# A change to a kernel

A Trainium2 kernel in raw Bass. Each change is traced through the code before it is run; then its result is given, and at the end why.

## The inputs

From the reference program:

~~~python
kernel_name = 'mk_cond_resid_d1_seqx_r4_3d6235'
_drawn_inputs = setup_inputs
def setup_inputs(seed: int=0):
    np.random.seed(seed)
    _w = jnp.asarray
    def _rec_inputs():
        import jax
        import jax.numpy as jnp
        _rk = jax.random.key(seed)
        x = -0.000125 + 0.9999 * jax.random.normal(jax.random.fold_in(_rk, 1), (64, 64, 1024), jnp.float32)
        _lenS = 64 - jax.random.randint(jax.random.fold_in(_rk, 7), (64,), 0, max(1, 64 // 4) + 1, jnp.int32)
        _lenS2 = 64 - jax.random.randint(jax.random.fold_in(_rk, 8), (64,), 0, max(1, 64 // 4) + 1, jnp.int32)
        itok_B_3_7 = jax.random.randint(jax.random.fold_in(_rk, 11), (64,), 3, 8, jnp.int32)
        return (x, itok_B_3_7)
    x, itok_B_3_7 = _rec_inputs()
    def _L0_cond_setup():
        import jax, jax.numpy as jnp
        import numpy as np
        RANK = 16
        ALPHA = 16.0
        SCALING = ALPHA / RANK
        N_ADAPTERS = 8
        IN_F = 1024
        OUT_F = 1024
        BATCH = 4
        SEQ = 512
        key = jax.random.key(seed)
        kx, ka, kb, ki = jax.random.split(key, 4)
        x = jax.random.normal(kx, (BATCH, SEQ, IN_F), dtype=jnp.float32)
        A = jax.random.normal(ka, (N_ADAPTERS, OUT_F, RANK), dtype=jnp.float32) * 0.02
        B = jax.random.normal(kb, (N_ADAPTERS, RANK, IN_F), dtype=jnp.float32) * 0.02
        adapter_ids = jax.random.randint(ki, (BATCH,), 0, N_ADAPTERS, dtype=jnp.int32)
        return {'x': x, 'A': A, 'B': B, 'adapter_ids': adapter_ids}
    _L0_cond_all = _L0_cond_setup()
    _L0_cond_in = {k: v for k, v in _L0_cond_all.items() if k in ('A', 'B')}
    del _L0_cond_all
    return {'x': x, 'itok_B_3_7': itok_B_3_7, 'L0_cond_A': _L0_cond_in['A'], 'L0_cond_B': _L0_cond_in['B']}
def setup_inputs(seed=0):
    import zlib
    import numpy as np
    out = dict(_drawn_inputs(seed))
    spreads = {}
    factors = {}
    for name, (base, spread) in spreads.items():
        noise = np.random.default_rng([zlib.crc32(name.encode()), seed]).standard_normal(out[name].shape)
        drawn = base * np.exp(spread * noise) if base else spread * noise
        out[name] = jnp.asarray(drawn.astype(out[name].dtype))
    for name, factor in factors.items():
        out[name] = (out[name] * factor).astype(out[name].dtype)
    return out
~~~

## The kernel

This version passes the check below.

~~~python
from contextlib import ExitStack
import numpy as np
import concourse.bass as bass
from concourse import mybir
def lora_kernel(nc: bass.Bass, x: bass.AP, ids: bass.AP, a_in: bass.AP, b_in: bass.AP, out: bass.AP):
    F32, F32R, I32 = mybir.dt.float32, mybir.dt.float32r, mybir.dt.int32
    ALU = mybir.AluOpType
    SEQS, SEQ, D = x.shape
    ADAPTERS, RANK, _ = b_in.shape
    P = 128
    CHUNKS = D // P
    PER_TILE = P // SEQ
    DUO_SEQS = 2 * PER_TILE
    DUOS = SEQS // DUO_SEQS
    TILES = 2 * DUOS
    BANK = 512
    HALF = CHUNKS // 2
    HALVES = D // BANK
    J = BANK // P
    QUAD = 2 * RANK
    K_UP = 4 * RANK
    UNITS = 4
    B_UNITS = 2
    A_BANKS = 4
    A_BY_ACT = (5, 7)
    A_BY_DVE = (0, 1, 2, 3, 4, 6)
    B_HOME, A_HOME, PARTS_HOME = TILES - 1, TILES - 2, TILES - 6
    B_OWN = CHUNKS * RANK
    WARM_UPS = 21
    BLOCKS = P // ADAPTERS
    A_UNITS = 8
    QUARTERS = 4
    PER_QUARTER = A_UNITS * J // QUARTERS
    rows = x.rearrange("s t d -> (s t) d").rearrange("(n p) d -> p n d", p=P)
    out_rows = out.rearrange("s t d -> (s t) d").rearrange("(n p) d -> p n d", p=P)
    LOADS = [(0, 1), (1, 2), (2, 4)] + [(t, t + 4) for t in range(4, 24, 4)] + [(24, 26), (26, 30), (30, 32)]
    STORES = ([(t, t + 4) for t in range(0, 12, 4)] + [(t, t + 2) for t in range(12, 24, 2)]
              + [(t, t + 1) for t in range(24, TILES)])
    LOAD_OF = {tile: n for n, (first, end) in enumerate(LOADS) for tile in range(first, end)}
    ctx = ExitStack()
    with ctx:
        def sb(name, shape, dt=F32):
            return ctx.enter_context(nc.sbuf_tensor(name, shape, dt))
        def pb(name, shape):
            return ctx.enter_context(nc.psum_tensor(name, shape, F32))
        def sem(name):
            return ctx.enter_context(nc.semaphore(name))
        x_all = sb("x_all", [P, TILES, D])
        id_row = sb("id_row", [1, SEQS], I32)
        b_table = sb("b_table", [P, ADAPTERS * B_OWN])
        a_table = sb("a_table", [P, ADAPTERS * BANK], F32R)
        ident = sb("ident", [P, P])
        x_t = [sb(f"x_t{i}", [P, CHUNKS, 2, P]) for i in range(2)]
        b_duo = [sb(f"b_duo{i}", [P, DUO_SEQS, CHUNKS, QUAD]) for i in range(2)]
        bx_parts = [sb(f"bx_parts{i}", [P, DUO_SEQS, P], F32R) for i in range(2)]
        a_duo = [sb(f"a_duo{i}", [P, DUO_SEQS, BANK], F32R) for i in range(2)]
        b_nat = x_all[:, B_HOME, :]
        a_nat = x_all[:, A_HOME, :]
        a_parts = (x_all[:, PARTS_HOME:A_HOME, :].rearrange("p n d -> p (n d)")
                   .rearrange("p (l k) -> p l k", k=P))
        t_bank = [pb(f"t_bank{i}", [P, BANK]) for i in range(2)]
        bx_bank = [pb(f"bx_bank{i}", [P, BANK]) for i in range(2)]
        y_banks = [pb(f"y_banks{i}", [P, D]) for i in range(2)]
        ids_loaded = sem("ids_loaded")
        a_loaded = sem("a_loaded")
        b_loaded = sem("b_loaded")
        x_loaded = [sem(f"x_loaded{n}") for n in range(len(LOADS))]
        stored = sem("stored")
        ident_steps = sem("ident_steps")
        parts_zeroed = sem("parts_zeroed")
        a_high_done = sem("a_high_done")
        a_rest_done = sem("a_rest_done")
        t_filled = sem("t_filled")
        t_copied = sem("t_copied")
        a_filled = sem("a_filled")
        a_copied_act = sem("a_copied_act")
        a_copied_dve = sem("a_copied_dve")
        a_gathered = sem("a_gathered")
        b_gathered = sem("b_gathered")
        bx_done = sem("bx_done")
        high_done = sem("high_done")
        rest_done = sem("rest_done")
        parts_done = sem("parts_done")
        y_filled = sem("y_filled")
        y_drained = sem("y_drained")
        block = ctx.enter_context(nc.Block())
        def a_bank(a):
            half = a % A_BANKS // 2
            return y_banks[a % 2][:, half * BANK:(half + 1) * BANK]
        def a_raw(quarter):
            size = PER_QUARTER * HALVES
            raw = a_nat[:, quarter * size * RANK:(quarter + 1) * size * RANK].rearrange("p (o r) -> p o r", r=RANK)
            return raw.unsqueeze(2).to_broadcast([P, size, 2, RANK])
        def a_part(quarter, part):
            both = (a_parts[:, quarter * PER_QUARTER:(quarter + 1) * PER_QUARTER, :]
                    .rearrange("p l (h e t r) -> p (l h) e t r", h=HALVES, e=2, t=2))
            return both[:, :, :, part, :]
        def a_columns(u):
            return (a_table[:, :].rearrange("k (a b l) -> k a b l", a=ADAPTERS, b=BLOCKS)
                    [:, :, :, u * J:(u + 1) * J])
        def a_filled_columns(u):
            return a_bank(u).rearrange("k (l a b) -> k a b l", l=J, a=ADAPTERS)
        def own_tokens(duo, first_row, end_row):
            blocks = (bx_parts[duo % 2][first_row:end_row, :, :]
                      .rearrange("k (t s) (b n) -> k t (s b) n", t=2, b=PER_TILE))
            return blocks[:, :, 0::PER_TILE + 1, :]
        @block.sync
        def _(sp):
            sp.dma_start(a_nat, a_in.rearrange("a (b o) r -> (a b) (o r)", b=BLOCKS)).then_inc(a_loaded, 16)
            for n, (first, end) in enumerate(LOADS):
                if end > PARTS_HOME:
                    sp.wait_ge(a_filled, A_UNITS)
                sp.dma_start(x_all[:, first:end, :], rows[:, first:end, :]).then_inc(x_loaded[n], 16)
            for first, end in STORES:
                sp.wait_ge(y_drained, end)
                sp.dma_start(out_rows[:, first:end, :], x_all[:, first:end, :]).then_inc(stored, 16)
            sp.wait_ge(stored, 16 * len(STORES))
        @block.gpsimd
        def _(pool):
            nc.gpsimd.memset(ident[:, :], 0.0).then_inc(ident_steps, 1)
            pool.wait_ge(ident_steps, 1)
            nc.gpsimd.affine_select(out=ident[:, :], in_=ident[:, :], compare_op=ALU.not_equal, fill=1.0,
                                    base=0, pattern=[[-1, P]], channel_multiplier=1).then_inc(ident_steps, 1)
            for i in range(2):
                nc.gpsimd.memset(bx_parts[i][:, :, :].bitcast(F32), 0.0).then_inc(parts_zeroed, 1)
            pool.wait_ge(ids_loaded, 16)
            def adapters_of(duo):
                return nc.values_load_multi_w_load_instructions(
                    id_row[0:1, duo * DUO_SEQS:(duo + 1) * DUO_SEQS], engines=[pool.engine],
                    min_val=0, max_val=ADAPTERS - 1,
                    skip_runtime_bounds_check_because="the ids are indices of the adapters")[1]
            def gather_b(duo, adapters):
                if duo >= 2:
                    pool.wait_ge(bx_done, duo - 1)
                for k in range(DUO_SEQS):
                    last = nc.gpsimd.tensor_copy(b_duo[duo % 2][:, k, :, :].rearrange("p c (e r) -> p c e r", e=2),
                                                 b_table[:, bass.ds(adapters[k] * B_OWN, B_OWN)]
                                                 .rearrange("p (c r) -> p c r", c=CHUNKS).unsqueeze(2)
                                                 .to_broadcast([P, CHUNKS, 2, RANK]))
                last.then_inc(b_gathered, 1)
            def gather_a(duo, adapters):
                if duo >= 2:
                    pool.wait_ge(y_filled, 2 * (duo - 1))
                for k in range(DUO_SEQS):
                    last = nc.gpsimd.tensor_copy(a_duo[duo % 2][:, k, :],
                                                 a_table[:, bass.ds(adapters[k] * BANK, BANK)])
                last.then_inc(a_gathered, 1)
            pool.wait_ge(t_copied, B_UNITS)
            here = adapters_of(0)
            gather_b(0, here)
            for duo in range(DUOS):
                if duo + 1 < DUOS:
                    after = adapters_of(duo + 1)
                    gather_b(duo + 1, after)
                if duo == 0:
                    pool.wait_ge(a_copied_act, len(A_BY_ACT))
                    pool.wait_ge(a_copied_dve, len(A_BY_DVE))
                gather_a(duo, here)
                here = after
        @block.tensor
        def _(pe):
            pe.wait_ge(ident_steps, 2)
            for _ in range(WARM_UPS):
                nc.tensor.transpose(t_bank[0][:, 0:P], ident[:, :], ident[:, :])
            pe.wait_ge(b_loaded, 16)
            for unit in range(B_UNITS):
                for c in range(HALF):
                    last = nc.tensor.transpose(bx_bank[unit][:, c * P:(c + 1) * P],
                                               b_nat[:, (unit * HALF + c) * P:(unit * HALF + c + 1) * P], ident[:, :])
                last.then_inc(t_filled, 1)
            def a_unit(a):
                if a % 2 == 0:
                    pe.wait_ge(a_rest_done, a // 2 + 1)
                before = a - A_BANKS
                if before in A_BY_ACT:
                    pe.wait_ge(a_copied_act, A_BY_ACT.index(before) + 1)
                if before in A_BY_DVE:
                    pe.wait_ge(a_copied_dve, A_BY_DVE.index(before) + 1)
                for j in range(J):
                    last = nc.tensor.transpose(a_bank(a)[:, j * P:(j + 1) * P], a_parts[:, a * J + j, :], ident[:, :])
                last.then_inc(a_filled, 1)
            def transpose_unit(duo, unit):
                tile, half = unit // 2, unit % 2
                if unit == 0 or duo == 0 and half == 0:
                    pe.wait_ge(x_loaded[LOAD_OF[2 * duo + tile]], 16)
                if duo or unit >= 2:
                    pe.wait_ge(t_copied, B_UNITS + UNITS * duo + unit - 1)
                for c in range(HALF):
                    at = (half * HALF + c) * P
                    last = nc.tensor.transpose(t_bank[unit % 2][:, c * P:(c + 1) * P],
                                               x_all[:, 2 * duo + tile, at:at + P], ident[:, :])
                last.then_inc(t_filled, 1)
            def down(duo, first, end):
                if first == 0:
                    pe.wait_ge(b_gathered, duo + 1)
                pe.wait_ge(t_copied, B_UNITS + UNITS * duo + (3 if end <= HALF else 4))
                for c in range(first, end):
                    for k in range(DUO_SEQS):
                        tile, s = k // PER_TILE, k % PER_TILE
                        last = nc.tensor.matmul(bx_bank[duo % 2][k * QUAD:(k + 1) * QUAD, 0:SEQ],
                                                b_duo[duo % 2][:, k, c, :],
                                                x_t[duo % 2][:, c, tile, s * SEQ:(s + 1) * SEQ],
                                                start=(c == 0), stop=(c == CHUNKS - 1))
                if end == CHUNKS:
                    last.then_inc(bx_done, 1)
            def up(duo):
                pe.wait_ge(a_gathered, duo + 1)
                pe.wait_ge(parts_done, duo + 1)
                for tile in range(2):
                    if duo == 0:
                        pe.wait_ge(a_copied_act, len(A_BY_ACT))
                        pe.wait_ge(a_copied_dve, len(A_BY_DVE))
                    else:
                        pe.wait_ge(y_drained, 2 * (duo - 1) + tile + 1)
                    for s in range(PER_TILE):
                        for h in range(HALVES):
                            ranks = slice(h * K_UP, (h + 1) * K_UP)
                            k = tile * PER_TILE + s
                            last = nc.tensor.matmul(y_banks[tile][:, h * BANK:(h + 1) * BANK],
                                                    bx_parts[duo % 2][ranks, k, :], a_duo[duo % 2][ranks, k, :],
                                                    start=(s == 0), stop=(s == PER_TILE - 1))
                    last.then_inc(y_filled, 1)
            for a in range(A_BANKS):
                a_unit(a)
            transpose_unit(0, 0)
            transpose_unit(0, 1)
            a_unit(A_BANKS)
            a_unit(A_BANKS + 1)
            transpose_unit(0, 2)
            transpose_unit(0, 3)
            a_unit(A_BANKS + 2)
            a_unit(A_BANKS + 3)
            for duo in range(DUOS):
                if duo + 1 < DUOS:
                    transpose_unit(duo + 1, 0)
                    transpose_unit(duo + 1, 1)
                down(duo, 0, HALF)
                if duo + 1 < DUOS:
                    transpose_unit(duo + 1, 2)
                    transpose_unit(duo + 1, 3)
                down(duo, HALF, CHUNKS)
                if duo:
                    up(duo - 1)
            up(DUOS - 1)
        @block.scalar
        def _(act):
            act.dma_start(b_nat, b_in.rearrange("a r i -> (a r) i")).then_inc(b_loaded, 16)
            act.dma_start(id_row[:, :], ids.rearrange("(o s) -> o s", o=1)).then_inc(ids_loaded, 16)
            def double_parts(duo):
                act.wait_ge(rest_done, duo + 1)
                nc.scalar.copy(own_tokens(duo, K_UP, 2 * K_UP),
                               own_tokens(duo, 0, K_UP)).then_inc(parts_done, 1)
            for quarter in range(QUARTERS):
                if quarter == 0:
                    act.wait_ge(a_loaded, 16)
                nc.scalar.copy(a_part(quarter, 0).bitcast(F32R), a_raw(quarter)).then_inc(a_high_done, 1)
            for unit in range(B_UNITS):
                act.wait_ge(t_filled, unit + 1)
                nc.scalar.copy(
                    b_table[:, :].rearrange("p (a c r) -> p c a r", a=ADAPTERS, c=CHUNKS)
                    [:, unit * HALF:(unit + 1) * HALF],
                    bx_bank[unit][:, :].rearrange("p (c a r) -> p c a r", c=HALF, a=ADAPTERS)).then_inc(t_copied, 1)
            def copy_x(duo, unit):
                tile, half = unit // 2, unit % 2
                act.wait_ge(t_filled, B_UNITS + UNITS * duo + unit + 1)
                nc.scalar.copy(x_t[duo % 2][:, half * HALF:(half + 1) * HALF, tile, :],
                               t_bank[unit % 2][:, :].rearrange("p (c n) -> p c n", c=HALF)).then_inc(t_copied, 1)
            def copy_a(a):
                act.wait_ge(a_filled, a + 1)
                nc.scalar.copy(a_columns(a), a_filled_columns(a)).then_inc(a_copied_act, 1)
            def split_high(duo):
                act.wait_ge(bx_done, duo + 1)
                if duo < 2:
                    act.wait_ge(parts_zeroed, duo + 1)
                else:
                    act.wait_ge(y_filled, 2 * (duo - 1))
                for k in range(DUO_SEQS):
                    s = k % PER_TILE
                    last = nc.scalar.copy(bx_parts[duo % 2][0:QUAD, k, s * SEQ:(s + 1) * SEQ],
                                          bx_bank[duo % 2][k * QUAD:(k + 1) * QUAD, 0:SEQ])
                last.then_inc(high_done, 1)
            for unit in range(UNITS):
                copy_x(0, unit)
            for a in A_BY_ACT:
                copy_a(a)
            for duo in range(DUOS):
                if duo + 1 < DUOS:
                    copy_x(duo + 1, 0)
                    copy_x(duo + 1, 1)
                if duo:
                    double_parts(duo - 1)
                if duo + 1 < DUOS:
                    copy_x(duo + 1, 2)
                    copy_x(duo + 1, 3)
                split_high(duo)
            double_parts(DUOS - 1)
        @block.vector
        def _(dve):
            for quarter in range(QUARTERS):
                dve.wait_ge(a_high_done, quarter + 1)
                nc.vector.tensor_tensor(a_part(quarter, 1).bitcast(F32R), a_raw(quarter), a_part(quarter, 0),
                                        ALU.subtract).then_inc(a_rest_done, 1)
            for a in A_BY_DVE:
                dve.wait_ge(a_filled, a + 1)
                nc.vector.tensor_copy(a_columns(a), a_filled_columns(a)).then_inc(a_copied_dve, 1)
            def split_rest(duo):
                dve.wait_ge(high_done, duo + 1)
                for k in range(DUO_SEQS):
                    s = k % PER_TILE
                    cols = slice(s * SEQ, (s + 1) * SEQ)
                    last = nc.vector.tensor_tensor(bx_parts[duo % 2][QUAD:K_UP, k, cols],
                                                   bx_bank[duo % 2][k * QUAD:(k + 1) * QUAD, 0:SEQ],
                                                   bx_parts[duo % 2][0:QUAD, k, cols], ALU.subtract)
                last.then_inc(rest_done, 1)
            def add_x(duo, tile):
                dve.wait_ge(y_filled, 2 * duo + tile + 1)
                here = x_all[:, 2 * duo + tile, :].rearrange("n (o h) -> n h o", h=HALVES)
                product = y_banks[tile][:, :].rearrange("n (h o) -> n h o", h=HALVES)
                nc.vector.tensor_tensor(here, product, here, ALU.add).then_inc(y_drained, 1)
            split_rest(0)
            for duo in range(1, DUOS):
                add_x(duo - 1, 0)
                split_rest(duo)
                add_x(duo - 1, 1)
            add_x(DUOS - 1, 0)
            add_x(DUOS - 1, 1)
def kernel(x, itok_B_3_7, L0_cond_A, L0_cond_B):
    import concourse.bacc as bacc
    from concourse.bass_utils import run_bass_kernel_spmd
    nc = bacc.Bacc("TRN2", target_bir_lowering=False, num_devices=1)
    arrays, args = {}, []
    for name, a in (("x", x), ("ids", itok_B_3_7), ("A", L0_cond_A), ("B", L0_cond_B)):
        a = np.ascontiguousarray(a)
        arrays[f"in_{name}"] = a
        args.append(nc.dram_tensor(f"in_{name}", a.shape, mybir.dt.from_np(a.dtype), kind="ExternalInput").ap())
    out = nc.dram_tensor("out_y", x.shape, mybir.dt.float32, kind="ExternalOutput").ap()
    lora_kernel(nc, *args, out)
    return run_bass_kernel_spmd(nc, [arrays], core_ids=[0]).results[0]["out_y"]
~~~

## The check

Each version is built for the chip and then run in the instruction-level simulator with its race detector on. The run must end, and the outputs must be finite and agree with the reference within bounds. A version can fail by a data race, a semaphore race, a deadlock, NaN or inf, wrong values, a read of memory that it has not written, or a refusal by the build. The simulator fills memory that was never written with NaN and refuses most reads of bytes that still belong to an earlier tile.

## Change 1, to the kernel above

~~~diff
--- before.py
+++ after.py
@@ -22,18 +22,20 @@
     UNITS = 4
     B_UNITS = 2
     A_BANKS = 4
-    A_BY_ACT = (5, 7)
-    A_BY_DVE = (0, 1, 2, 3, 4, 6)
-    B_HOME, A_HOME, PARTS_HOME = TILES - 1, TILES - 2, TILES - 6
+    A_BY_ACT = (1, 3, 5)
+    A_BY_DVE = (0, 2, 4, 6, 7)
+    B_HOME, A_HOME, PARTS_HOME, TURNED_HOME = TILES - 1, TILES - 2, TILES - 4, TILES - 6
     B_OWN = CHUNKS * RANK
     WARM_UPS = 21
-    BLOCKS = P // ADAPTERS
-    A_UNITS = 8
-    QUARTERS = 4
-    PER_QUARTER = A_UNITS * J // QUARTERS
+    SQUARE = 2 * RANK
+    PAIRS = ADAPTERS // 2
+    PER_ROW = BANK // SQUARE
+    SPLITS = 2
+    PER_SPLIT = PAIRS // SPLITS
     rows = x.rearrange("s t d -> (s t) d").rearrange("(n p) d -> p n d", p=P)
     out_rows = out.rearrange("s t d -> (s t) d").rearrange("(n p) d -> p n d", p=P)
-    LOADS = [(0, 1), (1, 2), (2, 4)] + [(t, t + 4) for t in range(4, 24, 4)] + [(24, 26), (26, 30), (30, 32)]
+    LOADS = [(t, t + 1) for t in range(6)] + [(t, t + 2) for t in range(6, 12, 2)]
+    LOADS += [(t, t + 4) for t in range(12, 24, 4)] + [(24, 26), (26, 30), (30, 32)]
     STORES = ([(t, t + 4) for t in range(0, 12, 4)] + [(t, t + 2) for t in range(12, 24, 2)]
               + [(t, t + 1) for t in range(24, TILES)])
     LOAD_OF = {tile: n for n, (first, end) in enumerate(LOADS) for tile in range(first, end)}
@@ -50,14 +52,16 @@
         b_table = sb("b_table", [P, ADAPTERS * B_OWN])
         a_table = sb("a_table", [P, ADAPTERS * BANK], F32R)
         ident = sb("ident", [P, P])
+        twice = sb("twice", [P, P], F32R)
         x_t = [sb(f"x_t{i}", [P, CHUNKS, 2, P]) for i in range(2)]
         b_duo = [sb(f"b_duo{i}", [P, DUO_SEQS, CHUNKS, QUAD]) for i in range(2)]
         bx_parts = [sb(f"bx_parts{i}", [P, DUO_SEQS, P], F32R) for i in range(2)]
         a_duo = [sb(f"a_duo{i}", [P, DUO_SEQS, BANK], F32R) for i in range(2)]
         b_nat = x_all[:, B_HOME, :]
         a_nat = x_all[:, A_HOME, :]
-        a_parts = (x_all[:, PARTS_HOME:A_HOME, :].rearrange("p n d -> p (n d)")
-                   .rearrange("p (l k) -> p l k", k=P))
+        a_parts = x_all[:, PARTS_HOME:A_HOME, :].rearrange("p n d -> p (n d)")
+        a_turned = x_all[:, TURNED_HOME:PARTS_HOME, :].rearrange("p n d -> p (n d)")
+        a_rounded = a_duo[1]
         t_bank = [pb(f"t_bank{i}", [P, BANK]) for i in range(2)]
         bx_bank = [pb(f"bx_bank{i}", [P, BANK]) for i in range(2)]
         y_banks = [pb(f"y_banks{i}", [P, D]) for i in range(2)]
@@ -68,8 +72,12 @@
         stored = sem("stored")
         ident_steps = sem("ident_steps")
         parts_zeroed = sem("parts_zeroed")
+        twice_zeroed = sem("twice_zeroed")
+        twice_filled = sem("twice_filled")
         a_high_done = sem("a_high_done")
         a_rest_done = sem("a_rest_done")
+        a_turned_done = sem("a_turned_done")
+        a_rounded_done = sem("a_rounded_done")
         t_filled = sem("t_filled")
         t_copied = sem("t_copied")
         a_filled = sem("a_filled")
@@ -87,29 +95,30 @@
         def a_bank(a):
             half = a % A_BANKS // 2
             return y_banks[a % 2][:, half * BANK:(half + 1) * BANK]
-        def a_raw(quarter):
-            size = PER_QUARTER * HALVES
-            raw = a_nat[:, quarter * size * RANK:(quarter + 1) * size * RANK].rearrange("p (o r) -> p o r", r=RANK)
-            return raw.unsqueeze(2).to_broadcast([P, size, 2, RANK])
-        def a_part(quarter, part):
-            both = (a_parts[:, quarter * PER_QUARTER:(quarter + 1) * PER_QUARTER, :]
-                    .rearrange("p l (h e t r) -> p (l h) e t r", h=HALVES, e=2, t=2))
-            return both[:, :, :, part, :]
-        def a_columns(u):
-            return (a_table[:, :].rearrange("k (a b l) -> k a b l", a=ADAPTERS, b=BLOCKS)
-                    [:, :, :, u * J:(u + 1) * J])
-        def a_filled_columns(u):
-            return a_bank(u).rearrange("k (l a b) -> k a b l", l=J, a=ADAPTERS)
+        def a_raw(split):
+            size = PER_SPLIT * PER_ROW * RANK
+            return a_nat[:, split * size:(split + 1) * size].rearrange("p (l r) -> p l r", r=RANK)
+        def a_part(split, part):
+            size = PER_SPLIT * BANK
+            return (a_parts[:, split * size:(split + 1) * size]
+                    .rearrange("p (l t r) -> p l t r", t=2, r=RANK)[:, :, part, :])
+        def a_columns(a):
+            return a_table[:, a * BANK:(a + 1) * BANK].rearrange("k (i m) -> k m i", i=SQUARE)
+        def a_filled_columns(a):
+            return a_bank(a).rearrange("k (m i) -> k m i", i=SQUARE)
         def own_tokens(duo, first_row, end_row):
             blocks = (bx_parts[duo % 2][first_row:end_row, :, :]
                       .rearrange("k (t s) (b n) -> k t (s b) n", t=2, b=PER_TILE))
             return blocks[:, :, 0::PER_TILE + 1, :]
         @block.sync
         def _(sp):
-            sp.dma_start(a_nat, a_in.rearrange("a (b o) r -> (a b) (o r)", b=BLOCKS)).then_inc(a_loaded, 16)
+            sp.dma_start(a_nat.rearrange("p (j w) -> p j w", j=PAIRS),
+                         a_in.rearrange("a (b m) r -> (a b) (m r)", m=PER_ROW).rearrange("(j p) w -> p j w", j=PAIRS)
+                         ).then_inc(a_loaded, 16)
             for n, (first, end) in enumerate(LOADS):
-                if end > PARTS_HOME:
-                    sp.wait_ge(a_filled, A_UNITS)
+                if end > TURNED_HOME:
+                    sp.wait_ge(t_filled, B_UNITS)
+                    sp.wait_ge(a_rounded_done, PAIRS)
                 sp.dma_start(x_all[:, first:end, :], rows[:, first:end, :]).then_inc(x_loaded[n], 16)
             for first, end in STORES:
                 sp.wait_ge(y_drained, end)
@@ -123,12 +132,17 @@
                                     base=0, pattern=[[-1, P]], channel_multiplier=1).then_inc(ident_steps, 1)
             for i in range(2):
                 nc.gpsimd.memset(bx_parts[i][:, :, :].bitcast(F32), 0.0).then_inc(parts_zeroed, 1)
+            nc.gpsimd.memset(twice[:, :].bitcast(F32), 0.0).then_inc(twice_zeroed, 1)
             pool.wait_ge(ids_loaded, 16)
             def adapters_of(duo):
                 return nc.values_load_multi_w_load_instructions(
                     id_row[0:1, duo * DUO_SEQS:(duo + 1) * DUO_SEQS], engines=[pool.engine],
                     min_val=0, max_val=ADAPTERS - 1,
                     skip_runtime_bounds_check_because="the ids are indices of the adapters")[1]
+            def round_a(j):
+                pool.wait_ge(a_turned_done, j + 1)
+                nc.gpsimd.tensor_copy(a_rounded[:, j, :], a_turned[:, j * BANK:(j + 1) * BANK]
+                                      ).then_inc(a_rounded_done, 1)
             def gather_b(duo, adapters):
                 if duo >= 2:
                     pool.wait_ge(bx_done, duo - 1)
@@ -145,9 +159,12 @@
                     last = nc.gpsimd.tensor_copy(a_duo[duo % 2][:, k, :],
                                                  a_table[:, bass.ds(adapters[k] * BANK, BANK)])
                 last.then_inc(a_gathered, 1)
-            pool.wait_ge(t_copied, B_UNITS)
             here = adapters_of(0)
-            gather_b(0, here)
+            for j in range(PAIRS):
+                round_a(j)
+                if j == PAIRS // 2 - 1:
+                    pool.wait_ge(t_copied, B_UNITS)
+                    gather_b(0, here)
             for duo in range(DUOS):
                 if duo + 1 < DUOS:
                     after = adapters_of(duo + 1)
@@ -168,21 +185,25 @@
                     last = nc.tensor.transpose(bx_bank[unit][:, c * P:(c + 1) * P],
                                                b_nat[:, (unit * HALF + c) * P:(unit * HALF + c + 1) * P], ident[:, :])
                 last.then_inc(t_filled, 1)
-            def a_unit(a):
-                if a % 2 == 0:
-                    pe.wait_ge(a_rest_done, a // 2 + 1)
-                before = a - A_BANKS
-                if before in A_BY_ACT:
-                    pe.wait_ge(a_copied_act, A_BY_ACT.index(before) + 1)
-                if before in A_BY_DVE:
-                    pe.wait_ge(a_copied_dve, A_BY_DVE.index(before) + 1)
-                for j in range(J):
-                    last = nc.tensor.transpose(a_bank(a)[:, j * P:(j + 1) * P], a_parts[:, a * J + j, :], ident[:, :])
+            def a_pair(j):
+                pe.wait_ge(a_rounded_done, j + 1)
+                if j == 0:
+                    pe.wait_ge(twice_filled, PAIRS)
+                for e in range(2):
+                    before = 2 * j + e - A_BANKS
+                    if before in A_BY_ACT:
+                        pe.wait_ge(a_copied_act, A_BY_ACT.index(before) + 1)
+                    if before in A_BY_DVE:
+                        pe.wait_ge(a_copied_dve, A_BY_DVE.index(before) + 1)
+                    half = slice(e * K_UP, (e + 1) * K_UP)
+                    last = nc.tensor.matmul(a_bank(2 * j + e), twice[half, :], a_rounded[half, j, :],
+                                            start=True, stop=True)
                 last.then_inc(a_filled, 1)
             def transpose_unit(duo, unit):
                 tile, half = unit // 2, unit % 2
-                if unit == 0 or duo == 0 and half == 0:
-                    pe.wait_ge(x_loaded[LOAD_OF[2 * duo + tile]], 16)
+                load = LOAD_OF[2 * duo + tile]
+                if unit == 0 or half == 0 and load > LOAD_OF[2 * duo]:
+                    pe.wait_ge(x_loaded[load], 16)
                 if duo or unit >= 2:
                     pe.wait_ge(t_copied, B_UNITS + UNITS * duo + unit - 1)
                 for c in range(HALF):
@@ -220,24 +241,24 @@
                                                     bx_parts[duo % 2][ranks, k, :], a_duo[duo % 2][ranks, k, :],
                                                     start=(s == 0), stop=(s == PER_TILE - 1))
                     last.then_inc(y_filled, 1)
-            for a in range(A_BANKS):
-                a_unit(a)
             transpose_unit(0, 0)
             transpose_unit(0, 1)
-            a_unit(A_BANKS)
-            a_unit(A_BANKS + 1)
             transpose_unit(0, 2)
             transpose_unit(0, 3)
-            a_unit(A_BANKS + 2)
-            a_unit(A_BANKS + 3)
+            a_pair(0)
+            a_pair(1)
             for duo in range(DUOS):
                 if duo + 1 < DUOS:
                     transpose_unit(duo + 1, 0)
                     transpose_unit(duo + 1, 1)
                 down(duo, 0, HALF)
+                if duo == 0:
+                    a_pair(2)
                 if duo + 1 < DUOS:
                     transpose_unit(duo + 1, 2)
                     transpose_unit(duo + 1, 3)
+                if duo == 0:
+                    a_pair(3)
                 down(duo, HALF, CHUNKS)
                 if duo:
                     up(duo - 1)
@@ -250,10 +271,9 @@
                 act.wait_ge(rest_done, duo + 1)
                 nc.scalar.copy(own_tokens(duo, K_UP, 2 * K_UP),
                                own_tokens(duo, 0, K_UP)).then_inc(parts_done, 1)
-            for quarter in range(QUARTERS):
-                if quarter == 0:
-                    act.wait_ge(a_loaded, 16)
-                nc.scalar.copy(a_part(quarter, 0).bitcast(F32R), a_raw(quarter)).then_inc(a_high_done, 1)
+            act.wait_ge(a_loaded, 16)
+            for split in range(SPLITS):
+                nc.scalar.copy(a_part(split, 0).bitcast(F32R), a_raw(split)).then_inc(a_high_done, 1)
             for unit in range(B_UNITS):
                 act.wait_ge(t_filled, unit + 1)
                 nc.scalar.copy(
@@ -266,7 +286,7 @@
                 nc.scalar.copy(x_t[duo % 2][:, half * HALF:(half + 1) * HALF, tile, :],
                                t_bank[unit % 2][:, :].rearrange("p (c n) -> p c n", c=HALF)).then_inc(t_copied, 1)
             def copy_a(a):
-                act.wait_ge(a_filled, a + 1)
+                act.wait_ge(a_filled, a // 2 + 1)
                 nc.scalar.copy(a_columns(a), a_filled_columns(a)).then_inc(a_copied_act, 1)
             def split_high(duo):
                 act.wait_ge(bx_done, duo + 1)
@@ -281,27 +301,42 @@
                 last.then_inc(high_done, 1)
             for unit in range(UNITS):
                 copy_x(0, unit)
-            for a in A_BY_ACT:
-                copy_a(a)
+            copy_a(A_BY_ACT[0])
             for duo in range(DUOS):
                 if duo + 1 < DUOS:
                     copy_x(duo + 1, 0)
                     copy_x(duo + 1, 1)
+                if duo == 0:
+                    copy_a(A_BY_ACT[1])
                 if duo:
                     double_parts(duo - 1)
                 if duo + 1 < DUOS:
                     copy_x(duo + 1, 2)
                     copy_x(duo + 1, 3)
+                if duo == 0:
+                    copy_a(A_BY_ACT[2])
                 split_high(duo)
             double_parts(DUOS - 1)
         @block.vector
         def _(dve):
-            for quarter in range(QUARTERS):
-                dve.wait_ge(a_high_done, quarter + 1)
-                nc.vector.tensor_tensor(a_part(quarter, 1).bitcast(F32R), a_raw(quarter), a_part(quarter, 0),
+            for half in range(HALVES):
+                dve.wait_ge(twice_zeroed, 1)
+                dve.wait_ge(ident_steps, 2)
+                for e in range(2):
+                    quad = slice((2 * e + half) * SQUARE, (2 * e + half + 1) * SQUARE)
+                    nc.vector.tensor_copy(twice[quad, half * K_UP:(half + 1) * K_UP].rearrange("p (e k) -> p e k", e=2),
+                                          ident[quad, quad].unsqueeze(1).to_broadcast([SQUARE, 2, SQUARE])
+                                          ).then_inc(twice_filled, 1)
+            for split in range(SPLITS):
+                dve.wait_ge(a_high_done, split + 1)
+                nc.vector.tensor_tensor(a_part(split, 1).bitcast(F32R), a_raw(split), a_part(split, 0),
                                         ALU.subtract).then_inc(a_rest_done, 1)
+                dve.wait_ge(a_rest_done, split + 1)
+                for j in range(split * PER_SPLIT, (split + 1) * PER_SPLIT):
+                    columns = slice(j * BANK, (j + 1) * BANK)
+                    nc.vector.transpose(a_turned[:, columns], a_parts[:, columns]).then_inc(a_turned_done, 1)
             for a in A_BY_DVE:
-                dve.wait_ge(a_filled, a + 1)
+                dve.wait_ge(a_filled, a // 2 + 1)
                 nc.vector.tensor_copy(a_columns(a), a_filled_columns(a)).then_inc(a_copied_dve, 1)
             def split_rest(duo):
                 dve.wait_ge(high_done, duo + 1)
@@ -314,8 +349,8 @@
                 last.then_inc(rest_done, 1)
             def add_x(duo, tile):
                 dve.wait_ge(y_filled, 2 * duo + tile + 1)
-                here = x_all[:, 2 * duo + tile, :].rearrange("n (o h) -> n h o", h=HALVES)
-                product = y_banks[tile][:, :].rearrange("n (h o) -> n h o", h=HALVES)
+                here = x_all[:, 2 * duo + tile, :]
+                product = y_banks[tile][:, :]
                 nc.vector.tensor_tensor(here, product, here, ALU.add).then_inc(y_drained, 1)
             split_rest(0)
             for duo in range(1, DUOS):
~~~

### Trace

1. Inventory in diff order.
- Constants: A_BY_ACT = (1,3,5), A_BY_DVE = (0,2,4,6,7), PARTS_HOME = 28, TURNED_HOME = 26, SQUARE = 32, PAIRS = 4, PER_ROW = 16, SPLITS = 2, PER_SPLIT = 2. LOADS is re-cut.
- Buffers: `twice` is new, `a_parts` becomes tiles 28-29, `a_turned` tiles 26-27, `a_rounded = a_duo[1]`. Four semaphores are new.
- Helpers: `a_raw`, `a_part`, `a_columns`, `a_filled_columns` are re-indexed.
- SP: the A load has a new shape; late loads wait on `t_filled` and `a_rounded_done`.
- Pool: memset of `twice`, `round_a`, and a moved `t_copied` wait.
- PE: `a_pair` matmuls replace `a_unit` transposes; the load wait and the order change.
- ACT: two A copies, and `copy_a` spread through duo 0.
- DVE: fill of `twice`, two subtracts, four transposes; `add_x` loses the (o h) permutation.

2. Names and space. Removed names are BLOCKS, A_UNITS, QUARTERS and PER_QUARTER; their users (`a_columns`, `a_raw`, `a_part`, the SP A load and wait, the ACT and DVE quarter loops) are rewritten. J stays defined and is now unused. SBUF grows by 512 bytes to about 193.3 KiB per partition, far from about 208. PSUM is unchanged.

3. A load. The source becomes 512 rows (a, b) with b in 0..63 and 256 words (m, r). Row stride is 256 and adapter stride 64*256, so the merge is regular. Splitting into j=4, p=128 gives p = e*64 + b, adapter 2j+e, output o = 16b + m. The destination [128,4,256] fills tile 30 exactly, with partitions in dim 0.

4. Parts. `a_raw(0)` is columns 0..511 as [128,32,16]; `a_part(0, t)` covers columns 0..1023 as l=32, t=2, r=16. Shapes agree. Pair j thus owns columns 512j..512j+511, at 32m + 16t + r. Split 1 covers pairs 2 and 3. Both parts are written before the transpose, which reads every column of its pair, so nothing unwritten is read.

5. DVE transpose. The Trainium skill's VectorE page says the transpose works in independent 32×32 blocks. Then `a_turned[32q+i, 512j+32m+c] = a_parts[32q+c, 512j+32m+i]`, with i = 16t+r, b = 32(q%2)+c, e = q//2. Each 512-column slice is 16 whole blocks, with F32 on both sides. Could it read the same engine's subtract too early? `dve.wait_ge(a_rest_done, split + 1)` stands between them, and ACT's half came in through `a_high_done`.

6. `twice`. At half=0, quads are rows 0-31 (e=0) and 64-95 (e=1), columns 0-63. At half=1, rows 32-63 and 96-127, columns 64-127. Each gets two 32×32 identities; [32,2,32] matches on both sides. Zeros come from the Pool memset, waited by `twice_zeroed`; ident by `ident_steps` 2. Four increments meet `twice_filled >= PAIRS` = 4. Input and output start in the same quadrant.

7. Does the matmul give the table's row layout? For e, K is rows 64e..64e+63. Output row 64h + 32e' + k equals a_rounded[(2e+h)*32 + k, j, :], so row (h, e', t, r), column 32m+c, holds A[2j+e, 512h+16c+m, r] in part t. `a_columns` sends bank column m*32+i to table column i*16+m, giving 16c+m = o-512h. The old rows were also (h e t r), matching the rows of `bx_parts`: 0-31 high, 32-63 rest, 64-127 doubled. The half meaning changed from o%2 to o//512. `up` writes half h at h*BANK, and the new `add_x` adds `y_banks[tile][:, :]` straight to `x_all`, so both permutations went together. Values agree.

8. Precision and legality. High and rest are rounded on their F32R write, and Pool's copy writes `a_rounded` as F32R. Multiplying by 1.0 and adding zeros changes nothing. Both operands are F32R, start at partition 0 or 64, N=512 fills one bank, M=128. All 64 K rows are finite, so no 0*NaN arises.

9. PSUM banks. Adapters 0..3 use (y0,h0), (y1,h0), (y0,h1), (y1,h1), and 4..7 repeat them. `a_pair(0)` and `a_pair(1)` meet fresh banks. `a_pair(2)`: before = 0 and 1, waiting dve>=1, act>=1. `a_pair(3)`: before = 2 and 3, dve>=2, act>=2. Those indices match the copy orders. The two row tiles of a pair write different banks. The single `a_filled` sits on the second matmul; the skill's TensorE page says matmuls complete in program order, so a//2+1 covers both: adapters 6 and 7 wait for 4.

10. Can the alias `a_rounded = a_duo[1]` be overwritten early? `gather_a(1)` has no `y_filled` wait since duo < 2. Before `gather_a(0)`, Pool waits `a_copied_act` 3 and `a_copied_dve` 5. The fifth DVE copy is adapter 7, which waited `a_filled` 4, hence all matmuls on `a_rounded` had finished. The alias is safe, and `gather_a(0)` uses the other buffer.

11. Late loads. (24,26) has end 26, not above TURNED_HOME, and touches no scratch. (26,30) and (30,32) wait. `a_rounded_done` 4 implies four turned slices read and `a_turned_done` 4, hence all reads of `a_parts`, both subtracts and both ACT reads of `a_nat`. `b_nat` in tile 31 is covered by `sp.wait_ge(t_filled, B_UNITS)`, the first two increments being the B transposes. A `t_filled` wait met only by one in-order engine is no semaphore race.

12. x waits. Duo 0 waits loads 0 and 1, duo 1 loads 2 and 3, duo 2 loads 4 and 5. Duo 3 has tiles 6,7 in load 6, waited at unit 0; duo 7 rewaits load 9; duo 13 waits (26,30); duo 15 waits (30,32). Every tile is covered, also for `add_x` through `y_filled`.

13. Deadlock walk.
- ACT: A copies, B copies (t_copied 2), x copies 0..3 (6), copy_a(1) on a_filled 1, x copies (8), copy_a(3) on a_filled 2, x copies (10), copy_a(5) on a_filled 3, split_high(0).
- PE: B transposes, T(0,0..3), pairs 0 and 1, T(1,0) on 5, T(1,1) on 6, down on b_gathered 1, pair 2 on act 1, T(1,2) on 7, T(1,3) on 8, pair 3 on act 2 and dve 2, down to the end.
- T(1,2) needs copy_x(1,0), behind copy_a(1), which needs only pair 0. Pair 3 needs copy_a(3), ahead of copy_x(1,2). copy_a(5) needs pair 2, already issued.
- Pool: round 0, 1, then `t_copied` 2 and gather_b(0), round 2, 3. The B copies need nothing from Pool beyond ident. DVE's transposes precede its `a_filled` waits. No cycle.

14. down(0) reuses `bx_bank[0]` after the B copy: its `t_copied` >= 5 covers this. down(2) follows up(0), which waited `parts_done` 1, unchanged. up(0) waits both full copy counts, 3 and 5, before writing y banks.

15. Weighing. No fault was found in layout, counts or order. The riskiest new access is `gather_a(1)` over `a_rounded`, closed by `pool.wait_ge(a_copied_dve, len(A_BY_DVE))`. What remains is the builder's acceptance of the fp32 block transpose and the small F32R fills, where no printed rule speaks against them. The forecast is a pass.

Verdict before the run: it passes the check (chance of passing: 88 in 100).

### Result

The version passed the check. It also gave the right result on a Trainium2 chip.

## Why change 1 passed

A near version failed with a data race:

~~~text
RaceCondition: Single-core race (core 0)
READ(x_all) without proper synchronization with prior op WRITE(x_all) that updates x_loaded3 to 16, but this READ only waited on x_loaded3 >= 0. The prior op is SDMA packets on HWDGE queue of SP (qSPDynamicHW) engines 0,1,2,3,4,5,6,7,8,9,10,11,12,13,14,15 (#4 on engine 0).
Prior Instruction I-56 :  SP DMACopy out=[dt.float32@x_all_set+3072:[[32768, 128], [1, 1024]]] in=[dt.float32@in_x_set+393216:[[1024, 128], [1, 1024]]] queue=qSPDynamicHW mode=Copy oob_is_err=True cce_op=AluOpType.bypass single_packet=False ant_dge_precooked=True  update:S[x_loaded3]+=16
[cut]
~~~

From that version to this one:

~~~diff
--- before.py
+++ after.py
@@ -202,6 +202,7 @@
             def transpose_unit(duo, unit):
                 tile, half = unit // 2, unit % 2
-                if unit == 0 or duo == 0 and half == 0:
-                    pe.wait_ge(x_loaded[LOAD_OF[2 * duo + tile]], 16)
+                load = LOAD_OF[2 * duo + tile]
+                if unit == 0 or half == 0 and load > LOAD_OF[2 * duo]:
+                    pe.wait_ge(x_loaded[load], 16)
                 if duo or unit >= 2:
                     pe.wait_ge(t_copied, B_UNITS + UNITS * duo + unit - 1)
~~~

The easiest break is the re-cut `LOADS`. Before the change, `(2, 4)` brought both tiles of duo 1 in one load, so the wait at unit 0 covered tile 3 too, and only duo 0 needed a second wait. Now `[(t, t + 1) for t in range(6)]` gives tiles 2, 3, 4 and 5 their own semaphores. The line that keeps it right is `if unit == 0 or half == 0 and load > LOAD_OF[2 * duo]:`. At duo 1, unit 2, half is 0 and load 3 > 2, so PE waits for `x_loaded[3]`. Duo 2 does the same with load 5 > 4. From duo 3 on both tiles share a load.

The near version kept `duo == 0 and half == 0`, so nothing waited for tile 3. Its message names the write `x_all_set+3072`, which is 3 × 1024, updating `x_loaded3`, and a read that waited only for `x_loaded3 >= 0`. It does not print the reader; likely it is the transpose in `transpose_unit(1, 2)`.

The deciding rule is on the DMA skill page: only the full increment of 16 says that the data landed, and the semaphores of the earlier loads say nothing of this one. Tile 5 lacked its wait as well in the near version, though its run stopped at tile 3.

The trace in hindsight. The forecast was right. Step 12 decided it: "duo 1 loads 2 and 3, duo 2 loads 4 and 5" recounts correctly against the new `LOADS`, and the shared loads 6, 9, (26,30) and (30,32) follow. It did not quote the condition that makes unit 2 wait, and step 15 ranked `gather_a(1)` as the riskiest access instead. The result settles the doubt in step 15 over the fp32 block transpose and the small F32R fills: the build took both, and the chip gave the right result.

To carry over. When a change splits one DMA load into several with their own semaphores, list for each tile which wait precedes its first read, and recheck every condition that skipped a wait because two tiles shared a load.
